# A change to a kernel

A Trainium2 kernel in raw Bass. Each change is traced through the code before it is run; then its result is given, and at the end why.

## The inputs

From the reference program:

~~~python
kernel_name = 'mk_gnn_resnorm_d1_gnn_r8_42d599'
_drawn_inputs = setup_inputs
def setup_inputs(seed: int=0):
    np.random.seed(seed)
    _w = jnp.asarray
    def _rec_inputs():
        import jax
        import jax.numpy as jnp
        _gk = jax.random.key(seed)
        x = -0.000202 + 1 * jax.random.normal(jax.random.fold_in(_gk, 1), (6250, 128), jnp.float32)
        src = jax.random.randint(jax.random.fold_in(_gk, 2), (100000,), 0, 6250, jnp.int32)
        dst = jnp.minimum((6250 * jax.random.uniform(jax.random.fold_in(_gk, 3), (100000,)) ** 2.0).astype(jnp.int32), 49999)
        _o = jnp.argsort(dst, stable=True)
        src = src[_o]
        dst = dst[_o]
        return (x, src, dst)
    x, src, dst = _rec_inputs()
    def _L0_gnn_setup():
        import jax, jax.numpy as jnp
        import numpy as np
        N_NODES = 6250
        N_EDGES = 100000
        NODE_DIM = 128
        HIDDEN = 256
        def _glorot(key, shape):
            fan_in, fan_out = (shape[0], shape[1])
            lim = np.sqrt(6.0 / (fan_in + fan_out)).astype(np.float32)
            return jax.random.uniform(key, shape, jnp.float32, -lim, lim)
        key = jax.random.key(seed)
        ks = jax.random.split(key, 12)
        node_features = jax.random.normal(ks[0], (N_NODES, NODE_DIM), jnp.float32)
        edge_index = jax.random.randint(ks[1], (2, N_EDGES), 0, N_NODES, jnp.int64)
        return {'node_features': node_features, 'edge_index': edge_index, 'Wm1': _glorot(ks[2], (2 * NODE_DIM, HIDDEN)), 'bm1': jnp.zeros((HIDDEN,), jnp.float32), 'Wm2': _glorot(ks[3], (HIDDEN, HIDDEN)), 'bm2': jnp.zeros((HIDDEN,), jnp.float32), 'Wm3': _glorot(ks[4], (HIDDEN, NODE_DIM)), 'bm3': jnp.zeros((NODE_DIM,), jnp.float32), 'Wn1': _glorot(ks[5], (2 * NODE_DIM, HIDDEN)), 'bn1': jnp.zeros((HIDDEN,), jnp.float32), 'Wn2': _glorot(ks[6], (HIDDEN, NODE_DIM)), 'bn2': jnp.zeros((NODE_DIM,), jnp.float32)}
    _L0_gnn_all = _L0_gnn_setup()
    _L0_gnn_in = {k: v for k, v in _L0_gnn_all.items() if k in ('Wm1', 'bm1', 'Wm2', 'bm2', 'Wm3', 'bm3', 'Wn1', 'bn1', 'Wn2', 'bn2')}
    del _L0_gnn_all
    return {'x': x, 'src': src, 'dst': dst, 'L0_gnn_Wm1': _L0_gnn_in['Wm1'], 'L0_gnn_bm1': _L0_gnn_in['bm1'], 'L0_gnn_Wm2': _L0_gnn_in['Wm2'], 'L0_gnn_bm2': _L0_gnn_in['bm2'], 'L0_gnn_Wm3': _L0_gnn_in['Wm3'], 'L0_gnn_bm3': _L0_gnn_in['bm3'], 'L0_gnn_Wn1': _L0_gnn_in['Wn1'], 'L0_gnn_bn1': _L0_gnn_in['bn1'], 'L0_gnn_Wn2': _L0_gnn_in['Wn2'], 'L0_gnn_bn2': _L0_gnn_in['bn2']}
def setup_inputs(seed=0):
    import zlib
    import numpy as np
    out = dict(_drawn_inputs(seed))
    spreads = {'L0_gnn_bm1': (0.0, 0.79),
     'L0_gnn_bm2': (0.0, 0.382),
     'L0_gnn_bm3': (0.0, 0.382),
     'L0_gnn_bn1': (0.0, 0.1),
     'L0_gnn_bn2': (0.0, 0.1)}
    factors = {}
    for name, (base, spread) in spreads.items():
        noise = np.random.default_rng([zlib.crc32(name.encode()), seed]).standard_normal(out[name].shape)
        drawn = base * np.exp(spread * noise) if base else spread * noise
        out[name] = jnp.asarray(drawn.astype(out[name].dtype))
    for name, factor in factors.items():
        out[name] = (out[name] * factor).astype(out[name].dtype)
    return out
~~~

## The kernel

This version passes the check below. Parts that the changes do not touch are left out, as marked.

~~~python
from contextlib import ExitStack
import numpy as np
import concourse.bass as bass
from concourse import mybir
F32 = mybir.dt.float32
F32R = mybir.dt.float32r
I32 = mybir.dt.int32
I16 = mybir.dt.int16
ALU = mybir.AluOpType
ACT = mybir.ActivationFunctionType
AX = mybir.AxisListType
P = 128
TB = 2
EB = TB * P
U = 8
R = 8
RB = 4
RC = 4
SPAN = 64
EPS = 1e-5
WHY = "worked out from nodes' numbers"
def gnn_layer(nc, x, src, dst, Wm1, bm1, Wm2, bm2, Wm3, bm3, Wn1, bn1, Wn2, bn2, out):
    N, D = x.shape
    (E,) = src.shape
    H = Wm1.shape[1]
    KH = H // P
    NW = -(-N // P)
    NLAST = N - (NW - 1) * P
    NB = -(-E // EB)
    NB = -(-NB // U) * U
    GR = 4
    BG = NB // GR
    NI = NB // U
    PAD_DST = NW * P - 1
    GW = 4
    NG = -(-NW // GW)
    HC = H + 2
    NFE = (NW * P - 1) // SPAN
    assert D == P and H == 2 * P and BG <= P and NI >= 3 and NW >= 4 and NW * P > N
    assert NW <= 64 and NFE < 128 and U == R and U % RB == 0 and U == 2 * RC
    a_table = nc.dram_tensor("a_table", [NW * P, H], F32, kind="Internal").ap()
    b_table = nc.dram_tensor("b_table", [(NW * P + SPAN) * 2, H], F32, kind="Internal").ap()
    rel_dram = nc.dram_tensor("rel_dram", [NB, EB], I16, kind="Internal").ap()
    mm_dram = nc.dram_tensor("mm_dram", [NB, 2], I32, kind="Internal").ap()
    with ExitStack() as ctx:
        def sb(name, shape, dt):
            return ctx.enter_context(nc.sbuf_tensor(name, shape, dt))
        def sem(name):
            return ctx.enter_context(nc.semaphore(name))
        f_x = sb("f_x", [P, NW, D], F32)
        agg = sb("agg", [P, NW * HC], F32)
        iota16 = sb("iota16", [P, TB, P], I16)
        node_half_i = sb("node_half_i", [P, NFE + 1], I32)
        node_half = sb("node_half", [P, NFE + 1], F32)
        first_node = sb("first_node", [P, NW], F32)
        src_idx = sb("src_idx", [P, NB * TB], I32)
        dst_col = sb("dst_col", [P, NB * TB], F32)
        words_sp = sb("words_sp", [1, NB], I32)
        words_act = sb("words_act", [1, NB + 8], I32)
        words_pe = sb("words_pe", [1, NB + 8], I32)
        words_dve = sb("words_dve", [1, NB + 8], I32)
        w2 = sb("w2", [P, 2, KH, H], F32R)
        b2_bc = sb("b2_bc", [P, TB, H], F32)
        b1_rows = sb("b1_rows", [2, 2 * H], F32R)
        b3_rows = sb("b3_rows", [2, D], F32R)
        bn2_rows = sb("bn2_rows", [2, D], F32R)
        w3 = sb("w3", [P, KH, D], F32)
        wn1 = sb("wn1", [P, 2, H], F32)
        wn2 = sb("wn2", [P, KH, D], F32)
        bn1_col = sb("bn1_col", [P, KH], F32)
        ones2 = sb("ones2", [2, P], F32R)
        ident = sb("ident", [P, P], F32)
        a_edge = sb("a_edge", [P, R * TB, H], F32)
        rel = sb("rel", [P, RC, 2 * EB], I16)
        b_win = sb("b_win", [P, RB, H], F32R)
        b_far = sb("b_far", [P, H], F32R)
        onehot_t = sb("onehot_t", [P, 3, EB], F32R)
        onehot = sb("onehot", [P, 3, TB, P], F32R)
        h1 = sb("h1", [P, 2, 2, KH * EB], F32R)
        h2_hi = sb("h2_hi", [P, 2, TB, HC], F32R)
        h2_lo = sb("h2_lo", [P, 2, TB, H], F32R)
        FAR = 2
        WORK = 13640
        work = sb("work", [P, WORK], F32)
        bank = [ctx.enter_context(nc.psum_tensor(f"bank{i}", [P, 512], F32)) for i in range(8)]
        SUM, SUM_MORE = 4, 5
        wab = h1[:, 0, :, :]
        xl = h1[:, 1, :, :]
        xh = h2_lo[:, :, :, :].rearrange("p s t h -> p s (t h)")
        class Carve:
            def __init__(self, region, limit):
                self.region, self.at, self.limit = region, 0, limit
            def __call__(self, *shape):
                cols = int(np.prod(shape))
                v = self.region[:, self.at:self.at + cols]
                self.at += cols
                assert self.at <= self.limit, self.at
                if len(shape) == 2:
                    return v.rearrange("p (a b) -> p a b", a=shape[0])
                if len(shape) == 3:
                    return v.rearrange("p (a b c) -> p a b c", a=shape[0], b=shape[1])
                if len(shape) == 4:
                    return v.rearrange("p (a b c d) -> p a b c d", a=shape[0], b=shape[1], c=shape[2])
                return v
        carve = Carve(a_edge[:, :, :].rearrange("p a h -> p (a h)"), R * TB * H)
        edges_in = carve(2 * GR * EB).bitcast(I32)
        row_in = carve(2 * NB).bitcast(I32)
        row_far = carve(NB + 2).bitcast(I32)
        row_more = carve(NB).bitcast(I32)
        row_flush = carve(NB).bitcast(I32)
        carve = Carve(work, WORK)
        row_win = carve(2 * NB).bitcast(I32)
        edges_f = carve(2 * GR, EB)
        rel_win = carve(GR, EB)
        rel16 = carve(GR * EB // 2).bitcast(I16)
        rows_in = carve(H + 2 * D)
        rows_hi = carve(H + 2 * D)
        rows_lo = carve(H + 2 * D)
        minmax = carve(2 * GR)
        minmax_i = carve(2 * GR).bitcast(I32)
        first_win = carve(GR).bitcast(I32)
        first_of_win = carve(GR)
        w_stage = carve(4 * H)
        a_out = carve(2, GW, H)
        b_out = carve(2, GW, 2, H)
        zeros = carve(2 * H)
        carve = Carve(work, WORK)
        f_cnt, f_rec = carve(2, GW), carve(2, GW)
        f_mean = carve(2, GW, HC)
        f_feat = carve(2, 3, GW * P)
        f_msg = carve(2, GW * P)
        f_hid = carve(2, KH, GW * P)
        f_y, f_out = carve(2, GW * D), carve(2, GW, D)
        f_bn, f_mv = carve(2, GW, 6), carve(2, GW, 2)
        f_ve, f_sd, f_rs = carve(2, GW), carve(2, GW), carve(2, GW)
        f_row = [h1[0:2, k, 0, :] for k in range(2)]
        s_w = sem("s_weights_loaded")
        s_b2 = sem("s_b2_loaded")
        s_w2in = sem("s_w2_loaded")
        s_w2s = sem("s_w2_split")
        s_edges = sem("s_edges_loaded")
        s_pad = sem("s_padding_set")
        s_zeros = sem("s_ident_zeroed")
        s_half = sem("s_half_nodes")
        s_const = sem("s_constants")
        s_wz = sem("s_words_zeroed")
        s_hi = sem("s_weights_hi")
        s_lo = sem("s_bias_parts")
        s_split = sem("s_weights_split")
        s_ef = sem("s_edges_as_float")
        s_mm = sem("s_min_max")
        s_wi = sem("s_min_max_int")
        s_rel = sem("s_edges_relative")
        s_scr = sem("s_scratch_stored")
        s_row = sem("s_rows_loaded")
        s_rw = sem("s_words_made")
        s_et = sem("s_edges_transposed")
        s_ec = sem("s_edge_columns")
        s_x = [sem(f"s_x_loaded{g}") for g in range(NG)]
        s_xz = sem("s_last_x_zeroed")
        s_xt = sem("s_x_transposed")
        s_xh = sem("s_x_hi")
        s_xl = sem("s_x_lo")
        s_ab = sem("s_ab_product")
        s_ac = sem("s_a_copied")
        s_as = [sem(f"s_a_stored{k}") for k in range(2)]
        s_bh = sem("s_b_hi")
        s_bl = sem("s_b_lo")
        s_bs = [sem(f"s_b_stored{k}") for k in range(2)]
        s_bz = sem("s_b_end_stored")
        s_zero = sem("s_agg_zeroed")
        s_g = [sem(f"s_gathered{t}") for t in range(R * TB)]
        s_rc = [sem(f"s_rel_loaded{c}") for c in range(RC)]
        s_bw = [sem(f"s_b_win_loaded{c}") for c in range(RB)]
        s_bf = sem("s_b_far_loaded")
        s_ta = sem("s_a_transposed")
        s_ot = sem("s_onehot_t_made")
        s_otf = sem("s_far_onehot_t_made")
        s_ex = sem("s_expanded")
        s_exf = sem("s_far_expanded")
        s_h1h = sem("s_h1_hi")
        s_h1l = sem("s_h1_lo")
        s_w2 = sem("s_h2_product")
        s_bits = sem("s_banks_written")
        s_sz = sem("s_sum_bank_zeroed")
        s_seed = sem("s_b2_in_bank")
        s_h2h = sem("s_h2_hi")
        s_h2l = sem("s_h2_lo")
        s_oh = sem("s_onehot_made")
        s_ohm = sem("s_further_onehot_made")
        s_sg = sem("s_segments_summed")
        s_sgm = sem("s_further_segments_summed")
        s_add = sem("s_sums_added")
        s_fin = sem("s_sums_finished")
        s_fw = sem("s_final_weights_loaded")
        s_f1 = sem("s_count_clamped")
        s_f2 = sem("s_count_inverted")
        s_fm = sem("s_mean")
        s_fmt = sem("s_mean_transposed")
        s_fc = sem("s_features_copied")
        s_fcx = sem("s_final_x_copied")
        s_fr = sem("s_mask_row")
        s_fg = sem("s_message_product")
        s_fa = sem("s_message_copied")
        s_fh = sem("s_hidden_product")
        s_fhr = sem("s_hidden_relu")
        s_fu = sem("s_update_product")
        s_fy = sem("s_residual_added")
        s_fn = sem("s_bn_stats")
        s_fv = sem("s_mean_variance")
        s_fe = sem("s_variance_eps")
        s_fs = sem("s_std")
        s_fq = sem("s_std_inverted")
        s_fo = sem("s_normalised")
        s_fst = [sem(f"s_out_stored{k}") for k in range(2)]
        def size(g):
            return min(GW, NW - g * GW) if 0 <= g < NG else 0
        def x_parts(g):
            return 1 if g < NG - 1 else 1 + (size(g) > 1)
        def pair(g, q):
            return 2 * g + q + 1
        def bodies(e, body):
            body(0)
            with e.Fori(1, NI - 1) as i:
                body(i)
            body(NI - 1)
        def there(i, k):
            return not isinstance(i, int) or 0 <= U * i + k < NB
        def steps(i):
            return range(U + 2) if isinstance(i, int) and i == NI - 1 else range(U)
        def load_words(e, words, first, n, top):
            return nc.values_load_multi_w_load_instructions(
                words[0:1, bass.ds(first, n)], engines=[e.engine], min_val=0, max_val=top,
                skip_runtime_bounds_check_because=WHY)[1]
        def within(v, low, top):
            return nc.s_assert_within(v, low, top, skip_runtime_bounds_check_because=WHY)
        ACT_TOP = PAD_DST + 2**13 * NFE
        PE_TOP = NFE + 128 * (NW - 1)
        DVE_TOP = (NW - 1) + 64 + 128 * NFE + 2**14 * (NW - 1)
        full = E // EB
        assert (GR - 1) * BG <= full
        loads = []
        for n in range(2):
            for g in range(GR):
                rows = min(full - g * BG, BG)
                if rows:
                    loads.append((n, g, 0, rows, EB))
            if E % EB:
                loads.append((n, GR - 1, rows, 1, E % EB))
        NPAIR = pair(NG - 1, (size(NG - 1) + 1) // 2 - 1)
        block = ctx.enter_context(nc.Block())
        @block.sync
        def _(sp):
            def load_x(g):
                n = size(g)
                whole = n if g < NG - 1 else n - 1
                if whole:
                    sp.dma_start(f_x[:, g * GW:g * GW + whole, :],
                                 x[g * GW * P:(g * GW + whole) * P, :].rearrange("(w p) d -> p w d", p=P)
                                 ).then_inc(s_x[g], 16)
                if whole < n:
                    sp.wait_ge(s_xz, 1)
                    sp.dma_start(f_x[0:NLAST, NW - 1, :], x[N - NLAST:N, :]).then_inc(s_x[g], 16)
            for g in range(2):
                load_x(g)
            sp.wait_ge(s_pad, 2)
            for n, g, row, rows, edges in loads:
                at, e0 = (n * GR + g) * EB, (g * BG + row) * EB
                sp.dma_start(edges_in[row:row + rows, at:at + edges],
                             (dst, src)[n][e0:e0 + rows * edges].rearrange("(b e) -> b e", e=edges)
                             ).then_inc(s_edges, 16)
            for g in range(2, NG):
                load_x(g)
            sp.wait_ge(s_const, 8)
            sp.dma_start(b_table[NW * P * 2:(NW * P + SPAN) * 2, :].rearrange("(p a) h -> p (a h)", a=2),
                         zeros[0:SPAN, :]).then_inc(s_bz, 16)
            sp.wait_ge(s_wi, 1)
            for g in range(GR):
                sp.dma_start(mm_dram[g * BG:(g + 1) * BG, :], minmax_i[0:BG, 2 * g:2 * g + 2]).then_inc(s_scr, 16)
            sp.wait_ge(s_scr, 16 * GR)
            sp.dma_start(row_in[0:1, :], mm_dram.rearrange("(o b) c -> o (b c)", o=1)).then_inc(s_row, 16)
            sp.wait_ge(s_rel, 2)
            for g in range(GR):
                sp.dma_start(rel_dram[g * BG:(g + 1) * BG, :],
                             rel16[0:BG, g * EB:(g + 1) * EB]).then_inc(s_scr, 16)
            for g in range(NG):
                n = size(g)
                sp.wait_ge(s_ac, pair(g, (n + 1) // 2 - 1))
                sp.dma_start(a_table[g * GW * P:(g * GW + n) * P, :].rearrange("(w p) h -> p w h", p=P),
                             a_out[:, g % 2, 0:n, :]).then_inc(s_as[g % 2], 16)
                sp.wait_ge(s_bl, pair(g, (n + 1) // 2 - 1))
                sp.dma_start(b_table[g * GW * P * 2:(g * GW + n) * P * 2, :]
                             .rearrange("(w p a) h -> p w (a h)", p=P, a=2),
                             b_out[:, g % 2, 0:n, :, :].rearrange("p w a h -> p w (a h)")
                             ).then_inc(s_bs[g % 2], 16)
            sp.dma_start(w3[:, :, :], Wm3.rearrange("(k p) d -> p k d", p=P)).then_inc(s_fw, 16)
            sp.dma_start(wn1[:, :, :], Wn1.rearrange("(k p) d -> p k d", p=P)).then_inc(s_fw, 16)
            sp.dma_start(wn2[:, :, :], Wn2.rearrange("(k p) d -> p k d", p=P)).then_inc(s_fw, 16)
            for k in range(KH):
                sp.dma_start(bn1_col[:, k:k + 1], bn1[k * P:(k + 1) * P].rearrange("(p o) -> p o", o=1)
                             ).then_inc(s_fw, 16)
            sp.wait_ge(s_scr, 32 * GR)
            sp.wait_ge(s_bz, 16)
            for k in range(2):
                sp.wait_ge(s_bs[k], 16 * ((NG + 1 - k) // 2))
            sp.wait_ge(s_rw, 10)
            def body(i):
                first = load_words(sp, words_sp, i * U, U, PAD_DST)
                for k in range(U):
                    if there(i, k - RB):
                        sp.wait_ge(s_ex, i * U + (k - RB + 1))
                    if k % 2 == 0:
                        sp.dma_start(rel[:, k // 2, :].rearrange("p (b e) -> p b e", b=2),
                                     rel_dram[bass.ds(i * U + k, 2), :].partition_broadcast(P)
                                     ).then_inc(s_rc[k // 2], 16)
                    sp.dma_start(b_win[:, k % RB, :].bitcast(F32),
                                 b_table[bass.ds(first[k] * 2, P), :]).then_inc(s_bw[k % RB], 16)
            bodies(sp, body)
            for g in range(NG):
                n = size(g)
                sp.wait_ge(s_fo, g + 1)
                whole = n - 1 if g == NG - 1 else n
                if whole:
                    sp.dma_start(out[g * GW * P:(g * GW + whole) * P, :].rearrange("(w p) d -> p w d", p=P),
                                 f_out[:, g % 2, 0:whole, :]).then_inc(s_fst[g % 2], 16)
                if whole < n:
                    sp.dma_start(out[N - NLAST:N, :], f_out[0:NLAST, g % 2, whole, :]).then_inc(s_fst[g % 2], 16)
            last = (NG - 1) % 2
            for k in range(2):
                sp.wait_ge(s_fst[k], 16 * ((NG + 1 - k) // 2 + (k == last and size(NG - 1) > 1)))
        @block.gpsimd
        def _(pool):
            pool.memset(edges_in[:, (GR - 1) * EB:GR * EB], PAD_DST).then_inc(s_pad, 1)
            pool.memset(edges_in[:, (2 * GR - 1) * EB:2 * GR * EB], 0).then_inc(s_pad, 1)
            pool.memset(f_x[:, NW - 1, :], 0.0).then_inc(s_xz, 1)
            pool.memset(ident[:, :], 0.0).then_inc(s_zeros, 1)
            pool.wait_ge(s_zeros, 1)
            pool.affine_select(out=ident[:, :], in_=ident[:, :], compare_op=ALU.not_equal, fill=1.0,
                               base=0, pattern=[[-1, P]], channel_multiplier=1).then_inc(s_const, 1)
            pool.memset(ones2[:, :].bitcast(F32), 1.0).then_inc(s_const, 1)
            pool.memset(h2_hi[:, :, :, H:HC].bitcast(F32), 1.0).then_inc(s_const, 1)
            pool.iota(node_half_i[:, :], pattern=[[P, NFE + 1]], base=0, channel_multiplier=1,
                      allow_small_or_imprecise_dtypes=True).then_inc(s_const, 1)
            pool.iota(first_node[:, :], pattern=[[P, NW]], base=0, channel_multiplier=0,
                      allow_small_or_imprecise_dtypes=True).then_inc(s_const, 1)
            pool.iota(iota16[:, :, :], pattern=[[0, TB], [1, P]], base=0, channel_multiplier=0,
                      allow_small_or_imprecise_dtypes=True).then_inc(s_const, 1)
            pool.memset(zeros[:, :], 0.0).then_inc(s_const, 1)
            pool.memset(words_act[0:1, :], 0).then_inc(s_wz, 1)
            pool.memset(words_pe[0:1, :], 0).then_inc(s_wz, 1)
            pool.memset(words_dve[0:1, :], 0).then_inc(s_wz, 1)
            pool.memset(row_flush[0:1, :], 1).then_inc(s_wz, 1)
            pool.memset(row_far[0:1, :], 0).then_inc(s_const, 1)
            pool.wait_ge(s_edges, 16 * len(loads))
            pool.tensor_copy(edges_f[0:BG, :, :], edges_in[0:BG, :].rearrange("p (g e) -> p g e", g=2 * GR)
                             ).then_inc(s_ef, 1)
            pool.memset(agg[:, :], 0.0).then_inc(s_zero, 1)
            for k in range(2):
                pool.wait_ge(s_as[k], 16 * ((NG + 1 - k) // 2))
            pool.wait_ge(s_ec, GR)
            pool.wait_ge(s_rw, 10)
            for b in range(NB):
                if b >= R:
                    pool.wait_ge(s_ta, b - R + 1)
                for t in range(TB):
                    pool.indirect_dma_start(a_edge[:, b % R * TB + t, :], None, a_table,
                                            bass.IndirectOffsetOnAxis(ap=src_idx[:, b * TB + t:b * TB + t + 1],
                                                                      axis=0)
                                            ).then_inc(s_g[b % R * TB + t], 16)
        @block.scalar
        def _(act):
            act.dma_start(w_stage[:, 0:2 * H].rearrange("p (k h) -> p k h", k=2),
                          Wm1.rearrange("(k p) h -> p k h", p=P)).then_inc(s_w, 16)
            act.dma_start(rows_in[0:2, 0:H], bm1.partition_broadcast(2)).then_inc(s_w, 16)
            act.dma_start(rows_in[0:2, H:H + D], bm3.partition_broadcast(2)).then_inc(s_w, 16)
            act.dma_start(rows_in[0:2, H + D:H + 2 * D], bn2.partition_broadcast(2)).then_inc(s_w, 16)
            act.dma_start(w_stage[:, 2 * H:4 * H].rearrange("p (k h) -> p k h", k=2),
                          Wm2.rearrange("(k p) h -> p k h", p=P)).then_inc(s_w2in, 16)
            for t in range(TB):
                act.dma_start(b2_bc[:, t, :], bm2.partition_broadcast(P)).then_inc(s_b2, 16)
            act.wait_ge(s_w, 64)
            act.copy(wab[:, 0, :], w_stage[:, 0:2 * H]).then_inc(s_hi, 1)
            act.copy(rows_hi[0:2, :].bitcast(F32R), rows_in[0:2, :]).then_inc(s_hi, 1)
            for g in range(NG + 1):
                if g == 1:
                    act.wait_ge(s_w2in, 16)
                    act.copy(w2[:, 0, :, :].rearrange("p k h -> p (k h)"), w_stage[:, 2 * H:4 * H]
                             ).then_inc(s_hi, 1)
                n = size(g)
                if n:
                    act.wait_ge(s_xt, g + 1)
                    if g >= 2:
                        act.wait_ge(s_ab, pair(g - 2, 1))
                    act.copy(xh[:, g % 2, 0:n * P], bank[g % 2][:, 0:n * P]).then_inc(s_xh, 1)
                n = size(g - 1)
                for q in range((n + 1) // 2):
                    m = min(n - 2 * q, 2)
                    k = (g - 1) % 2
                    act.wait_ge(s_ab, pair(g - 1, q))
                    if g >= 3 and q == 0:
                        act.wait_ge(s_as[k], (g - 1) // 2 * 16)
                        act.wait_ge(s_bs[k], (g - 1) // 2 * 16)
                    act.copy(a_out[:, k, 2 * q:2 * q + m, :],
                             bank[2 + q][:, 0:m * H].rearrange("p (w h) -> p w h", h=H)).then_inc(s_ac, 1)
                    act.copy(b_out[:, k, 2 * q:2 * q + m, 0, :].bitcast(F32R),
                             bank[4 + q][:, 0:m * H].rearrange("p (w h) -> p w h", h=H)).then_inc(s_bh, 1)
            act.wait_ge(s_b2, 32)
            act.wait_ge(s_bits, 3)
            act.wait_ge(s_rw, 10)
            more = act.alloc_register("far_rows_act")
            act.reg_mov(more, 1)
            def load_far(word):
                with act.If(word > 2**13 - 1):
                    with act.Fori(1, within(word >> 13, 1, NFE) + 1) as j:
                        act.wait_ge(s_exf, more)
                        act.reg_add(more, more, 1)
                        node = within((word & (2**13 - 1)) + j * SPAN, 0, NW * P)
                        act.dma_start(b_far[:, :].bitcast(F32), b_table[bass.ds(node * 2, P), :]
                                      ).then_inc(s_bf, 16)
            def body(i):
                if isinstance(i, int) and i == 0:
                    load_far(load_words(act, words_act, 0, 1, ACT_TOP)[0])
                word = load_words(act, words_act, i * U + 1, U, ACT_TOP)
                for k in steps(i):
                    if there(i, k):
                        act.wait_ge(s_ex, i * U + (k + 1))
                        act.activation(h1[:, k % 2, 0, :], bank[k % 2][:, :], ACT.Relu).then_inc(s_h1h, 1)
                        if there(i, k - 2):
                            act.wait_ge(s_h2l, i * U + (k - 1))
                        act.copy(bank[2 + k % 2][:, :], b2_bc[:, :, :].rearrange("p t h -> p (t h)")
                                 ).then_inc(s_seed, 1)
                    if there(i, k - 1):
                        act.wait_ge(s_w2, i * U + k)
                        act.activation(h2_hi[:, (k - 1) % 2, :, 0:H],
                                       bank[2 + (k - 1) % 2][:, :].rearrange("p (t h) -> p t h", t=TB),
                                       ACT.Relu).then_inc(s_h2h, 1)
                    if there(i, k) and there(i, k + 1):
                        load_far(word[k])
            bodies(act, body)
            for g in range(NG + 4):
                n = size(g - 1)
                if n:
                    act.wait_ge(s_fg, g)
                    if g >= 3:
                        act.wait_ge(s_fh, g - 2)
                    act.copy(f_msg[:, (g - 1) % 2, 0:n * P], bank[4][:, 0:n * P]).then_inc(s_fa, 1)
                n = size(g)
                if n:
                    act.wait_ge(s_fmt, g + 1)
                    if g >= 2:
                        act.wait_ge(s_fg, g - 1)
                    act.copy(f_feat[:, g % 2, 0, 0:n * P], bank[0][:, 0:n * P]).then_inc(s_fc, 1)
                n = size(g - 2)
                if n:
                    act.wait_ge(s_fh, g - 1)
                    if g >= 4:
                        act.wait_ge(s_fu, g - 3)
                    for h in range(KH):
                        act.activation(f_hid[:, g % 2, h, 0:n * P], bank[5 + h][:, 0:n * P],
                                       ACT.Relu, bias=bn1_col[:, h:h + 1]).then_inc(s_fhr, 1)
                n = size(g)
                if n:
                    act.copy(f_feat[:, g % 2, 2, 0:n * P], bank[2][:, 0:n * P]).then_inc(s_fcx, 1)
                n = size(g - 4)
                if n:
                    act.wait_ge(s_fe, g - 3)
                    act.activation(f_sd[:, g % 2, 0:n], f_ve[:, g % 2, 0:n], ACT.Sqrt).then_inc(s_fs, 1)
        @block.vector
        def _(dve):
            dve.wait_ge(s_const, 8)
            dve.wait_ge(s_wz, 4)
            dve.wait_ge(s_hi, 2)
            dve.tensor_tensor(wab[:, 1, :], w_stage[:, 0:2 * H], wab[:, 0, :].bitcast(F32), ALU.subtract
                              ).then_inc(s_split, 1)
            dve.tensor_tensor(rows_lo[0:2, :], rows_in[0:2, :], rows_hi[0:2, :], ALU.subtract
                              ).then_inc(s_lo, 1)
            dve.wait_ge(s_lo, 1)
            dve.tensor_scalar(rows_hi[0:2, :], rows_hi[0:2, :], ident[0:2, 0:1], None, ALU.mult
                              ).then_inc(s_lo, 1)
            dve.wait_ge(s_lo, 2)
            for to, a in ([(b1_rows[:, j * H:(j + 1) * H], slice(0, H)) for j in range(2)]
                          + [(b3_rows[:, :], slice(H, H + D))]
                          + [(bn2_rows[:, :], slice(H + D, H + 2 * D))]):
                dve.scalar_tensor_tensor(to, rows_lo[0:2, a], ident[0:2, 1:2], rows_hi[0:2, a],
                                         ALU.mult, ALU.add).then_inc(s_split, 1)
            dve.tensor_single_scalar(node_half_i[:, :], node_half_i[:, :], 1, ALU.arith_shift_right
                                     ).then_inc(s_half, 1)
            dve.wait_ge(s_half, 1)
            dve.tensor_copy(node_half[:, :], node_half_i[:, :]).then_inc(s_half, 1)
            def split_w2():
                dve.wait_ge(s_hi, 3)
                dve.tensor_tensor(w2[:, 1, :, :].rearrange("p k h -> p (k h)"), w_stage[:, 2 * H:4 * H],
                                  w2[:, 0, :, :].rearrange("p k h -> p (k h)").bitcast(F32), ALU.subtract
                                  ).then_inc(s_w2s, 1)
            def find_windows():
                dve.wait_ge(s_ef, 1)
                dst_f = edges_f[0:BG, 0:GR, :]
                for n, op in enumerate((ALU.min, ALU.max)):
                    dve.tensor_reduce(minmax[0:BG, n:2 * GR:2], dst_f, AX.X, op).then_inc(s_mm, 1)
                dve.wait_ge(s_mm, 2)
                dve.tensor_copy(minmax_i[0:BG, :], minmax[0:BG, :]).then_inc(s_wi, 1)
                dve.tensor_tensor(rel16[0:BG, :].rearrange("p (g e) -> p g e", g=GR), dst_f,
                                  minmax[0:BG, 0:2 * GR:2].unsqueeze(2).to_broadcast([BG, GR, EB]), ALU.subtract
                                  ).then_inc(s_rel, 1)
                dve.wait_ge(s_wi, 1)
                dve.tensor_single_scalar(first_win[0:BG, :], minmax_i[0:BG, 0:2 * GR:2], 7, ALU.arith_shift_right
                                         ).then_inc(s_wi, 1)
                dve.wait_ge(s_wi, 2)
                dve.tensor_scalar(first_of_win[0:BG, :], first_win[0:BG, :], float(P), None, ALU.mult
                                  ).then_inc(s_wi, 1)
                dve.wait_ge(s_wi, 3)
# ... lines 512 to 514 left out
            def make_words():
                dve.wait_ge(s_row, 16)
                lowest, highest = row_in[0:1, 0:2 * NB:2], row_in[0:1, 1:2 * NB:2]
                low_win, high_win = row_win[0:1, 0:2 * NB:2], row_win[0:1, 1:2 * NB:2]
                far = row_far[0:1, 0:NB]
                dve.tensor_single_scalar(row_win[0:1, :], row_in[0:1, :], 7, ALU.arith_shift_right
                                         ).then_inc(s_rw, 1)
                dve.tensor_copy(words_sp[0:1, :], lowest).then_inc(s_rw, 1)
# ... lines 523 to 525 left out
                dve.tensor_tensor(row_more[0:1, :], high_win, low_win, ALU.subtract).then_inc(s_rw, 1)
                dve.tensor_tensor(row_flush[0:1, 0:NB - 1], row_win[0:1, 2:2 * NB:2], row_win[0:1, 0:2 * NB - 2:2],
                                  ALU.not_equal).then_inc(s_rw, 1)
                dve.wait_ge(s_rw, 6)
# ... lines 530 to 580 left out
            def make_onehot_t(k):
                at = k % 2 * EB
                dve.tensor_scalar(onehot_t[:, k % 2, :], rel[:, k // 2 % RC, at:at + EB],
                                  node_half[:, 0:1], None, ALU.is_equal).then_inc(s_ot, 1)
            def make_far_onehot_t(k, j):
                dve.wait_ge(s_exf, far_t)
                dve.reg_add(far_t, far_t, 1)
                at = k % 2 * EB
                dve.tensor_scalar(onehot_t[:, FAR, :], rel[:, k // 2 % RC, at:at + EB],
                                  node_half[:, bass.ds(j, 1)], None, ALU.is_equal).then_inc(s_otf, 1)
            def far_onehots_t(k, word):
                spans = (word >> 7) & 127
                with dve.If(spans > 0):
                    with dve.Fori(1, within(spans, 1, NFE) + 1) as j:
                        make_far_onehot_t(k, j)
            def make_onehot(slot, i, k, w, done):
                dve.scalar_tensor_tensor(
                    onehot[:, slot, :, :], iota16[:, :, :], first_node[:, bass.ds(w, 1)],
                    dst_col[:, bass.ds(i * (U * TB) + k * TB, TB)].unsqueeze(2).to_broadcast([P, TB, P]),
                    ALU.add, ALU.is_equal).then_inc(done, 1)
            def make_further_onehot(i, k, j):
                dve.reg_add(more, more, 1)
                make_onehot(FAR, i, k, j, s_ohm)
            def add_sums(b, w):
                dve.wait_ge(s_add, added)
                dve.reg_add(added, added, 1)
                sums = agg[:, bass.ds(w * HC, HC)]
                return dve.tensor_tensor(sums, bank[b][:, 0:HC], sums, ALU.add).then_inc(s_add, 1)
# ... lines 609 to 629 left out
            def body(i):
# ... lines 631 to 638 left out
                for k in steps(i):
# ... lines 640 to 650 left out
                    if there(i, k) and there(i, k + 1):
                        if (k + 1) % 2 == 0:
                            dve.wait_ge(s_rc[(k + 1) // 2 % RC], (i + (k + 1) // U) * 16 + 16)
                        make_onehot_t(k + 1)
                    if there(i, k - 1):
# ... lines 656 to 667 left out
            def reciprocal_counts(g):
                n, k = size(g), g % 2
                dve.tensor_scalar(f_cnt[:, k, 0:n], agg3[:, g * GW:g * GW + n, H:H + 1]
                                  .rearrange("p w o -> p (w o)"), 1.0, None, ALU.max).then_inc(s_f1, 1)
                dve.wait_ge(s_f1, g + 1)
                dve.reciprocal(f_rec[:, k, 0:n], f_cnt[:, k, 0:n]).then_inc(s_f2, 1)
            def means(g):
                n, k = size(g), g % 2
                for j in range(n):
                    ins = dve.tensor_scalar(f_mean[:, k, j, :], agg[:, (g * GW + j) * HC:(g * GW + j + 1) * HC],
                                            f_rec[:, k, j:j + 1], None, ALU.mult)
                ins.then_inc(s_fm, 1)
# ... lines 680 to 731 left out
        def _(pe):
# ... lines 733 to 767 left out
            for n in range(2):
                for g in range(GR):
                    for t in range(TB):
                        rows = edges_f[0:BG, GR + g, :] if n == 0 else rel_win[0:BG, g, :]
                        ins = pe.transpose(bank[n * GR + g][:, t * BG:(t + 1) * BG], rows[:, t * P:(t + 1) * P],
                                           ident[0:BG, 0:BG])
# ... lines 774 to 787 left out
            def expand(rows, hot, k):
                for h in range(KH):
                    ins = pe.matmul(bank[k % 2][:, h * EB:(h + 1) * EB], rows[:, h * P:(h + 1) * P], hot,
                                    start=False, stop=True, skip_group_check=True)
                return ins
            def expand_far(k):
                pe.reg_add(far_e, far_e, 1)
                pe.wait_ge(s_otf, far_e)
                pe.reg_add(far_b, far_b, 16)
                pe.wait_ge(s_bf, far_b)
                expand(b_far[:, :], onehot_t[:, FAR, :], k).then_inc(s_exf, 1)
            def sum_segments(to, slot, k, start):
                for t in range(TB):
                    pe.matmul(to[:, 0:HC], onehot[:, slot, t, :], h2_hi[:, k % 2, t, :], start=(start and t == 0),
                              stop=False, skip_group_check=True)
                    ins = pe.matmul(to[:, 0:H], onehot[:, slot, t, :], h2_lo[:, k % 2, t, :], start=False,
                                    stop=(t == TB - 1), skip_group_check=True)
                return ins
            def sum_further(k):
                pe.reg_add(more, more, 1)
                pe.wait_ge(s_ohm, more)
                sum_segments(bank[SUM_MORE], FAR, k, True).then_inc(s_sgm, 1)
            def body(i):
                words = load_words(pe, words_pe, i * U, len(steps(i)), PE_TOP)
                for k in steps(i):
                    word = words[k]
                    if there(i, k):
# ... lines 815 to 827 left out
                        pe.wait_ge(s_ot, i * U + (k + 1))
                        pe.wait_ge(s_bw[k % RB], i * (U // RB * 16) + (k // RB * 16 + 16))
                        expand(b_win[:, k % RB, :], onehot_t[:, k % 2, :], k).then_inc(s_ex, 1)
                    if there(i, k - 1):
                        j = (k - 1) % 2
# ... lines 833 to 901 left out
_INS = ["x", "src", "dst"] + ["L0_gnn_" + n for n in
                              ("Wm1", "bm1", "Wm2", "bm2", "Wm3", "bm3", "Wn1", "bn1", "Wn2", "bn2")]
def kernel(**inputs):
# ... lines 905 to 909 left out
    for name in _INS:
        a = np.ascontiguousarray(inputs[name])
        arrays[f"in_{name}"] = a
        args.append(nc.dram_tensor(f"in_{name}", a.shape, mybir.dt.from_np(a.dtype), kind="ExternalInput").ap())
    shape = inputs["x"].shape
    args.append(nc.dram_tensor("out_0", shape, F32, kind="ExternalOutput").ap())
# ... lines 916 to 919 left out
~~~

## The check

Each version is built for the chip and then run in the instruction-level simulator with its race detector on. The run must end, and the outputs must be finite and agree with the reference within bounds. A version can fail by a data race, a semaphore race, a deadlock, NaN or inf, wrong values, a read of memory that it has not written, or a refusal by the build. The simulator fills memory that was never written with NaN and refuses most reads of bytes that still belong to an earlier tile.

## Change 1, to the kernel above

~~~diff
--- before.py
+++ after.py
@@ -12,10 +12,10 @@
 P = 128
 TB = 2
 EB = TB * P
-U = 8
-R = 8
+U = 4
+R = 4
 RB = 4
-RC = 4
+RC = 2
 SPAN = 64
 EPS = 1e-5
 WHY = "worked out from nodes' numbers"
@@ -80,7 +80,7 @@
         h2_hi = sb("h2_hi", [P, 2, TB, HC], F32R)
         h2_lo = sb("h2_lo", [P, 2, TB, H], F32R)
         FAR = 2
-        WORK = 13640
+        WORK = 16400
         work = sb("work", [P, WORK], F32)
         bank = [ctx.enter_context(nc.psum_tensor(f"bank{i}", [P, 512], F32)) for i in range(8)]
         SUM, SUM_MORE = 4, 5
@@ -104,12 +104,12 @@
                 return v
         carve = Carve(a_edge[:, :, :].rearrange("p a h -> p (a h)"), R * TB * H)
         edges_in = carve(2 * GR * EB).bitcast(I32)
+        carve = Carve(work, WORK)
+        row_win = carve(2 * NB).bitcast(I32)
         row_in = carve(2 * NB).bitcast(I32)
         row_far = carve(NB + 2).bitcast(I32)
         row_more = carve(NB).bitcast(I32)
         row_flush = carve(NB).bitcast(I32)
-        carve = Carve(work, WORK)
-        row_win = carve(2 * NB).bitcast(I32)
         edges_f = carve(2 * GR, EB)
         rel_win = carve(GR, EB)
         rel16 = carve(GR * EB // 2).bitcast(I16)
~~~

### Trace

1. The diff, hunk by hunk.
   - Constants: `U`, `R` 8→4 and `RC` 4→2. This touches loop trips, `a_edge`, `rel`, `s_g`, `s_rc` and every `i * U` count.
   - `WORK` 13640→16400, the size of `work`.
   - `row_in`, `row_far`, `row_more`, `row_flush` move from the carve of `a_edge` to the carve of `work`, after `row_win`.

2. Do the asserts hold? NB starts at 391 and rounds up to 392 under U=4, as under U=8. BG = 98 and NI = 98. `U == R`, `U % RB == 0` and `U == 2 * RC` read 4==4, 0 and 4==4. All hold.

3. Do the carves fit? `a_edge` has 4·2·256 = 2048 columns, and `edges_in` takes 2·4·256 = 2048, exactly full. In `work`: 784+784+394+392+392 = 2746; edges_f, rel_win and rel16 bring 6330; the three row buffers 7866; small ones 7890; w_stage 8914; a_out 10962; b_out 15058; zeros 15570. That is below 16400. The final-phase carve is about 10.4K columns.

4. Does SBUF hold it? `work` grows 11040 B, `a_edge` gives back 8192 and `rel` 2048, so the net is +800 B. Adding every `sb` tensor: 103108 B through `bn1_col`, 1024 for ones2 and ident, 8192 a_edge, 2048 rel, 4096 b_win, 1024 b_far, 6144 one-hots, 8192 h1, 8224 h2, 65600 work, giving 207652 B. The Trainium skill's SBUF page gives about 208 KiB usable, 212992 B. It fits.

5. Are the moved rows safe in their new place? `row_in` is written by the SP DMA after `s_scr`, and `make_words` waits `s_row` 16 before reading it. `row_flush` and `row_far` are memset by Pool under `s_wz` and `s_const`, and DVE waits 4 and 8 on these. The final-phase views overlay them only after the loops, and ACT passed `act.wait_ge(s_rw, 10)` first. The gathers now overwrite only `edges_in`, behind `pool.wait_ge(s_ec, GR)`, whose columns derive from `edges_f`. Some of `make_words` is left out, but the printed lines show no clash.

6. Does the gather ring still balance? Batch b≥4 waits `s_ta >= b-3`, so batch b-4 has been transposed out of slot b%4. The PE waits on `s_g` are left out. `b_win` has RB=4: at i=1, k=0 SP waits `s_ex >= 1`, batch 0 expanded, then refills slot 0. PE waits `i*16+16`, one load per slot per body. Those agree. The word loads reach 388+6 = 394 for PE, inside 400.

7. `rel` ring, semaphore counts. Each body loads slot `k // 2` at k=0 and k=2, one load per slot. DVE waits `(i + (k + 1) // U) * 16 + 16` on `s_rc[(k + 1) // 2 % RC]`: k=1 gives slot 1, i·16+16; k=3 gives slot 0, (i+1)·16+16. The counts match.

8. `rel` ring, reuse. Does the wait in front of the refill cover both batches of the pair?
   - At i=0 no waits apply (k-4<0): slot 0 gets batches 0, 1 and slot 1 gets 2, 3.
   - At i=1, k=0 SP waits `s_ex >= 4 + (0 - 4 + 1)` = 1, then the DMA writes all of `rel[:, 0, :]` with batches 4 and 5.
   - `s_ex` = 1 means only that PE finished `expand` for batch 0, behind `pe.wait_ge(s_ot, 1)`.
   - Batch 1 reads `rel[:, 0, 256:512]` in `make_onehot_t(1)`, issued by DVE in its step k=0. That is the second `s_ot` increment, which `s_ex` = 1 does not require. `make_far_onehot_t` for batch 1 reads the same half.

9. Could another printed line order them? With RC=4 the slot held batches b-8 and b-7, and `s_ex >= b-3` covered both. With RC=2 it holds b-4 and b-3, and only b-4 is covered. The `b_win` wait of batch 5 (`s_ex >= 2`) comes after the `rel` DMA is issued. `s_rc` orders load before read, not read before the next load. Middle trip i=50, k=2: wait `s_ex >= 199`, batch 198 done; batch 199's half of slot 1 is overwritten unprotected. Last trip i=97, k=0: wait 385, batch 384 done, batch 385 exposed. Parts of DVE's and PE's `body` are left out, but batch 0's expansion cannot be inferred from the printed lines to follow batch 1's one-hot.

10. Weighing: space and moved rows close, and counts agree, so no hang is seen. The one fault is the refill of `rel` by SP's DMA against DVE reads of the pair's second batch, unordered from i=1 on. A late read would also give wrong one-hots, but the unordered access is met first. The forecast is a data race on `rel`.

Verdict before the run: it fails with a data race (chance of passing: 4 in 100).

### Result

The version failed with a data race.

~~~text
RaceCondition: Single-core race (core 0)
READ(rel) without proper synchronization with prior op WRITE(rel) that updates s_rel_loaded0 to 32, but this READ only waited on s_rel_loaded0 >= 16. The prior op is SDMA packets on HWDGE queue of SP (qSPDynamicHW) engines 0,1,2,3,4,5,6,7,8,9,10,11,12,13,14,15 (#70 on engine 0).
Prior Instruction I-219 :  SP DMACopy out=[dt.int16@rel_set:[[1024, 128], [1, 512]], R64[SP_bcreg0_lo:SP_bcreg0_hi]] in=[dt.int16@rel_dram_set:R[SP_tmp_217][[0, 128], [1, 512]], R64[SP_bcreg0_lo:SP_bcreg0_hi]] queue=qSPDynamicHW mode=Copy oob_is_err=True cce_op=AluOpType.bypass single_packet=False ant_dge_precooked=True  update:S[s_rel_loaded0]+=16
Current Instruction I-4090 : DVE TensorScalarPtr out=[dt.float32r@onehot_t_set+256:[[768, 128], [1, 256]]] in=[dt.int16@rel_set+256:[[1024, 128], [1, 256]], dt.float32@node_half_set:[[98, 128], [1, 1]]] op0=AluOpType.is_equal reverse0=False op1=AluOpType.bypass reverse1=False apply_transpose=False is_tensor_scalar_addr=False is_scalar_tensor_tensor=False is_tensor_tensor_scan=False negate_second_output=False  update:S[s_onehot_t_made]++1
~~~

## Trying a fix

Step 8 found this fault. The prior write, reaching `s_rel_loaded0` 32, is SP's slot-0 refill at i=1; the read at `rel_set+256`, backed only by 16, is batch 1's `make_onehot_t`. `RC` 2 exposed it. Each even-k refill needs both old batches expanded.

~~~diff
--- before.py
+++ after.py
@@ -309,5 +309,5 @@
                 for k in range(U):
                     if there(i, k - RB):
-                        sp.wait_ge(s_ex, i * U + (k - RB + 1))
+                        sp.wait_ge(s_ex, i * U + (k - RB + 2 - k % 2))
                     if k % 2 == 0:
                         sp.dma_start(rel[:, k // 2, :].rearrange("p (b e) -> p b e", b=2),
~~~

Before batch b's pair is loaded, SP now waits for `s_ex` b-2, so batch b-3 is expanded behind its `s_ot` count. Odd k keeps its old count. Batch b-3 needs neither load held back, so no cycle shows. Far reads are likely covered, since ACT reads the bank after `s_ex`. The left-out lines could still hide a fault of the smaller rings or moved rows, but the printed counts and space agree. Chance of passing: 88 in 100.

The patched version passed the check.

The run confirms the forecast: the wider wait removes the race with no deadlock; the patched version was not run on a chip. The patch cures the fault and keeps all of the change. As the wait stands ahead of both loads, the even-k `b_win` load also waits one batch more than its own slot needs. No other printed refill needs mending.

## Why change 1 failed

The rule comes from the code and the message: a load semaphore orders load before read, not read before the next load. In the passing kernel `RC = 4` meant that a refill at even batch b replaced b-8 and b-7, both covered by `s_ex >= b-3`.

The Trainium skill's overview says engines are parallel and synchronise only through semaphores, so a chip can lose batch 1's indices when DVE lags (not run).

The trace in hindsight. The forecast was right, and step 8 decided it. The numbers recount: 15570 columns in `work`, 207652 B in SBUF, waits of 199 and 385 in step 9. Step 9 rightly kept open whether left-out lines of DVE's and PE's `body` order the read; the result settles that none does. The safety of the moved rows in step 5 rested partly on left-out lines of `make_words`; the patched version, which keeps the rows in `work`, passes. The far one-hot's part in the race is not named by the message.

To carry over. When a ring that holds more than one batch per slot is shortened, recompute for the refill which batches the slot then holds, and check that the wait before it covers the reads of all of them, not only the first.
